# A change to a kernel

A Trainium2 kernel in Tile. Each change is traced through the code before it is run; then its result is given, and at the end why.

## The inputs

From the reference program:

~~~python
kernel_name = 'mk_gnn_resnorm_d2_gnn_r32_04fd47'
~~~

The reference program's inputs, by name, type and shape:

~~~text
x: float32 [3125, 128]
src: int32 [100000]
dst: int32 [100000]
edge_attr_16: float32 [100000, 16]
edge_type_4: int32 [100000]
L0_gnn_W: float32 [128, 128]
L0_gnn_b: float32 [128]
L1_gnn_rel_emb: float32 [4, 8]
L1_gnn_W_l: float32 [4, 128, 512]
L1_gnn_b_l: float32 [4, 512]
L1_gnn_W_r: float32 [4, 128, 512]
L1_gnn_b_r: float32 [4, 512]
L1_gnn_W_e: float32 [4, 24, 512]
L1_gnn_att: float32 [4, 4, 128]
L1_gnn_bias: float32 [4, 128]
L1_gnn_gate: float32 [4]
L1_gnn_g1: float32 [128]
L1_gnn_bt1: float32 [128]
L1_gnn_g2: float32 [128]
L1_gnn_bt2: float32 [128]
L1_gnn_Wf1: float32 [128, 256]
L1_gnn_bf1: float32 [256]
L1_gnn_Wf2: float32 [256, 128]
L1_gnn_bf2: float32 [128]
~~~

## The kernel

This version passes the check below. Parts that the changes do not touch are left out, as marked.

~~~python
from contextlib import ExitStack
import concourse.bass as bass
import concourse.tile as tile
from concourse import mybir
from concourse.bass import ds
from concourse.masks import make_identity
from concourse._compat import with_exitstack
F32 = mybir.dt.float32
I32 = mybir.dt.int32
U16 = mybir.dt.uint16
BF16 = mybir.dt.bfloat16
AF = mybir.ActivationFunctionType
OP = mybir.AluOpType
AX = mybir.AxisListType
ENG = mybir.EngineType
PSUM = bass.MemoryType.PSUM
DRAM = bass.MemoryType.DRAM
P = 128
N = 3125
E = 100000
F = 128
R = 4
H = 4
HC = H * F
DE = 16
DR = 8
NB = P - DE
NBLK = -(-N // NB)
NK = NBLK * R
EP = 125
EJ = E // EP
NCH = 4
CJ = EJ // NCH
NT = (E + NK * (P - 1)) // P
NTC = -(-NT // P)
PW = 2 + DE
TW = HC + H
BIG = 1.0e30
EPS = 1.0e-5
SLOPE = 0.2
# ... lines 41 to 43 left out
def general(ctx: ExitStack, tc: tile.TileContext, a, out):
    nc = tc.nc
    NLAST = N - (NBLK - 1) * NB
    consts = ctx.enter_context(tc.tile_pool(name="consts", bufs=1))
    dram = ctx.enter_context(tc.tile_pool(name="dram", bufs=1, space=DRAM))
# ... lines 49 to 53 left out
    def bcast(src, n, parts):
        return bass.AP(tensor=src.tensor, offset=src.offset, ap=[[0, parts], [1, n]])
    ident = consts.tile([P, P], F32, name="ident")
    make_identity(nc, ident)
    iota_nb = consts.tile([P, NB], F32, name="iota_nb")
    nc.gpsimd.iota(iota_nb, pattern=[[1, NB]], base=0, channel_multiplier=0,
                   allow_small_or_imprecise_dtypes=True)
    ones = consts.tile([P, P], F32, name="ones")
# ... lines 62 to 69 left out
    with tc.tile_pool(name="srt", bufs=1) as srt, tc.tile_pool(name="srt2", bufs=3) as srt2, \
            tc.tile_pool(name="srtp", bufs=1, space=PSUM) as srtp:
# ... lines 72 to 86 left out
        nc.gpsimd.iota(lt_i, pattern=[[1, EP]], base=0, channel_multiplier=-1)
        nc.vector.tensor_scalar(lt, lt_i, 0.0, None, op0=OP.is_gt)
        tcol = srt.tile([P, NTC], F32, name="tcol")
        nc.gpsimd.iota(tcol, pattern=[[P, NTC]], base=0, channel_multiplier=1,
                       allow_small_or_imprecise_dtypes=True)
# ... lines 92 to 100 left out
        nc.vector.scalar_tensor_tensor(key_b, blk, float(R), typ_i, op0=OP.mult, op1=OP.add)
# ... lines 102 to 137 left out
        base = srt.tile([EP, NCH, NK], F32, name="base")
# ... lines 139 to 168 left out
        for keep, of in ((keep0, blk_i), (keep1, key_f)):
# ... lines 170 to 196 left out
    edges = ctx.enter_context(tc.tile_pool(name="edges", bufs=1))
    sp = edges.tile([P, NT, PW], F32, name="sp")
    nc.sync.dma_start(sp, sorted_d.rearrange("(p t) w -> p t w", p=P))
    def src_of(t):
        return bass.IndirectOffsetOnAxis(ap=sp[:, t, 0:1].bitcast(I32), axis=0)
    h_all = edges.tile([NB, NBLK, F], F32, name="h_all")
    with tc.tile_pool(name="l0c", bufs=1) as l0c, tc.tile_pool(name="l0", bufs=4) as l0, \
            tc.tile_pool(name="l0p", bufs=4, space=PSUM) as l0p:
# ... lines 205 to 214 left out
        accp = l0.tile([NB, F + 1], F32, name="acc0")
# ... lines 216 to 225 left out
            acc = l0.tile([NB, F + 1], F32, name="acc0")
# ... lines 227 to 240 left out
    with tc.tile_pool(name="m0c", bufs=1) as m0c, tc.tile_pool(name="m0", bufs=3) as m0, \
            tc.tile_pool(name="m0p", bufs=2, space=PSUM) as m0p:
# ... lines 243 to 250 left out
            xb = m0.tile([NB, F], F32, name="xb")
# ... lines 252 to 282 left out
    l1c = ctx.enter_context(tc.tile_pool(name="l1c", bufs=1))
    wl = l1c.tile([F, R, TW], F32, name="wl")
# ... lines 285 to 289 left out
    with tc.tile_pool(name="tbc", bufs=1) as tbc, tc.tile_pool(name="tb", bufs=2) as tb, \
            tc.tile_pool(name="tbp", bufs=2, space=PSUM) as tbp:
        wr = tbc.tile([F, R, TW], F32, name="wr")
# ... lines 293 to 295 left out
        cw = tbc.tile([DR + 2, R, HC], F32, name="cw")
# ... lines 297 to 299 left out
        cr = tbc.tile([DR + 2, R], F32, name="cr")
# ... lines 301 to 303 left out
        cb = tbc.tile([NB, R, TW], F32, name="cb")
        for r in range(R):
            cp = tbp.tile([NB, HC], F32, name="xp")
# ... lines 307 to 309 left out
        def with_att(w, n):
            for r in range(R):
                tmp = tb.tile([P, HC], F32, name="tmp")
# ... lines 313 to 322 left out
        for b in range(NBLK):
            htp = tbp.tile([F, NB], F32, name="htp")
            nc.tensor.transpose(htp, h_all[:, b], ident[:NB, :NB])
            ht = tb.tile([F, NB], F32, name="ht")
            nc.scalar.activation(ht, htp, AF.Copy)
            row = tb.tile([NB, R, TW], F32, name="row")
            xa = tbp.tile([NB, R, H], F32, name="xa")
            for r in range(R):
                xp = tbp.tile([NB, HC], F32, name="xp")
# ... lines 332 to 336 left out
    with tc.tile_pool(name="at", bufs=3) as at, tc.tile_pool(name="atp", bufs=1, space=PSUM) as atp:
# ... lines 338 to 343 left out
        def stage_a(t):
# ... lines 345 to 349 left out
            k = nc.values_load(key_i[0:1, t:t + 1], engines=[ENG.SP], min_val=0, max_val=NK - 1,
                               skip_runtime_bounds_check_because="clamped when computed")
# ... lines 352 to 365 left out
        def stage_c(t):
            d = T[t]
            r = nc.values_load(rel_i[0:1, t:t + 1], engines=[ENG.PE, ENG.DVE], min_val=0, max_val=R - 1,
                               skip_runtime_bounds_check_because="masked when computed")
# ... lines 370 to 384 left out
        def stage_d(t):
# ... lines 386 to 389 left out
            tm = at.tile([NB, H], F32, name="tm")
# ... lines 391 to 394 left out
            me = at.tile([NB, H], F32, name="meff")
# ... lines 396 to 415 left out
        def stage_f(t):
# ... lines 417 to 420 left out
            dn = atp.tile([NB, H], F32, name="sm", bufs=2)
# ... lines 422 to 438 left out
    with tc.tile_pool(name="fc", bufs=1) as fc, tc.tile_pool(name="fw", bufs=1) as fw, \
            tc.tile_pool(name="fp", bufs=2, space=PSUM) as fp:
        def row(name, n, parts=NB):
# ... lines 442 to 472 left out
        for b in range(NBLK):
            ag = fw.tile([NB, R, TW], F32, name="ag")
            for r in range(R):
                k = b * R + r
                lk = nc.values_load(last1_i[0:1, k:k + 1], engines=[ENG.SP], min_val=0, max_val=NT,
                                    skip_runtime_bounds_check_because="a tile's index or NT by construction")
# ... lines 479 to 507 left out
            tmp = fw.tile([NB, F], F32, name="tmp")
# ... lines 509 to 513 left out
        for b in range(NBLK):
# ... lines 515 to 518 left out
            tp = fp.tile([F, NB], F32, name="hm")
# ... lines 520 to 555 left out
W = 12
WW = 16
UQ, UP = 80, 152
WA = 32
WQ = 64
# ... lines 561 to 566 stand in the diff
NP = 3200
NB2 = NP // P
NPW = NP + WQ
XW = HC + H
RW = 4 * P + 2
LO = -1.0e28
class Ordered:
    def __init__(self, tc, engine):
        self.tc, self.engine, self.last = tc, engine, None
    def __getattr__(self, name):
# ... lines 577 to 580 left out
                self.tc.add_manual_dep(ins.ins, self.last,
                                       mybir.DependencyInfo(mybir.DependencyClass.NoSync, mybir.DependencyReason.DATA),
                                       reason="order of issue")
            self.last = ins.ins.name
            return ins
# ... lines 586 to 591 stand in the diff
@with_exitstack
def gnn_kernel(ctx: ExitStack, tc: tile.TileContext, a, out):
    nc = tc.nc
    fp_ = ctx.enter_context(tc.tile_pool(name="flag", bufs=1))
    flag = fp_.tile([1, 1], I32, name="flag")
    windows(tc, a, out, flag)
    v = nc.values_load(flag[0:1, 0:1], min_val=0, max_val=1,
                       skip_runtime_bounds_check_because="a comparison's result")
# ... lines 600 to 602 left out
def windows(ctx: ExitStack, tc: tile.TileContext, a, out, flag):
    nc = tc.nc
    cst = ctx.enter_context(tc.tile_pool(name="cst", bufs=1))
    dram = ctx.enter_context(tc.tile_pool(name="fdram", bufs=1, space=DRAM))
    S = {}
    seg_d = S["seg_d"] = dram.tile([TT, P], BF16, name="seg_d")
    rm_d = S["rm_d"] = dram.tile([TT, RW], BF16, name="rm_d")
    fl_d = dram.tile([3, TT], F32, name="fl_d")
    eam_d = dram.tile([NQ, P, 512], F32, name="eam_d")
    xl_d = dram.tile([NP * R, XW], F32, name="xl_d")
    xr_d = dram.tile([NP * R * 2, HC], F32, name="xr_d")
# ... lines 614 to 620 stand in the diff
    tk = S["tk"] = cst.tile([16, 2 * TT], BF16, name="tk")
    ns2 = S["ns2"] = cst.tile([16, 2 * TT], BF16, name="ns2")
    iw = cst.tile([P, P], F32, name="iw")
    pid = cst.tile([P, 1], I32, name="pid")
# ... lines 625 to 631 stand in the diff
    make_identity(nc, ident)
    nc.gpsimd.iota(iw, pattern=[[1, P]], base=0, channel_multiplier=0, allow_small_or_imprecise_dtypes=True)
    nc.gpsimd.iota(pid, pattern=[[0, 1]], base=0, channel_multiplier=1)
    nc.gpsimd.iota(ir, pattern=[[1, R]], base=0, channel_multiplier=0, allow_small_or_imprecise_dtypes=True)
    def bcast(src, n, parts):
        return bass.AP(tensor=src.tensor, offset=src.offset, ap=[[0, parts], [1, n]])
    def of_tile(t, col):
        return bass.IndirectOffsetOnAxis(ap=col[:, t:t + 1], axis=0)
    xr_n = xr_d.rearrange("(n k) c -> n k c", k=2 * R)
    def node(t, eng):
        return nc.values_load(d0_i[0:1, t:t + 1], engines=[eng], min_val=0, max_val=N - 1,
                              skip_runtime_bounds_check_because="a node's number")
    def onehot8(pool, g, w, ve=nc.vector):
# ... lines 645 to 648 left out
    def ints(pool, name, op, v, op2=None, v2=None):
        t = pool.tile([P, 1], I32, name=name)
        nc.vector.tensor_scalar(t, pid, v, v2, op0=op, op1=op2) if op2 else \
            nc.vector.tensor_scalar(t, pid, v, None, op0=op)
        f = pool.tile([P, 1], F32, name=name + "f")
        nc.vector.tensor_copy(f, t)
# ... lines 655 to 664 stand in the diff
        with tc.tile_pool(name="pr", bufs=1) as pr, tc.tile_pool(name="prp", bufs=2, space=PSUM) as prp:
            n0 = (TC - 1) * TR * P
            full = (E - n0) // P
            def rows(name, key, pad, eng):
                t = pr.tile([TR, TC, P], I32, name=name)
                nc.vector.memset(t[:, TC - 1], pad)
# ... lines 671 to 676 left out
            def floats(name, t):
                f = pr.tile([TR, TC, P], F32, name=name)
                nc.vector.tensor_copy(f, t)
                return f
            def to_e(dst_t, f):
                for c0, c1 in ((0, 4), (4, TC)):
                    tp = prp.tile([P, 4, TR], F32, name="tp")
                    for c in range(c0, c1):
# ... lines 685 to 690 stand in the diff
            thr = pr.tile([1, NQ], F32, name="thr")
            nc.vector.memset(thr, 0.0)
# ... lines 693 to 706 stand in the diff
            for i, e in enumerate((0, P - 1)):
                fp_ = prp.tile([TC, TR], F32, name="fp_")
                nc.tensor.transpose(fp_, dst[:, :, e], ident[:TR, :TR])
                nc.vector.tensor_copy(fl[:, i], fp_)
            ti = pr.tile([TC, TR], F32, name="ti")
            nc.gpsimd.iota(ti, pattern=[[1, TR]], base=0, channel_multiplier=TR,
                           allow_small_or_imprecise_dtypes=True)
# ... lines 714 to 716 left out
            for k, t1 in ((2, 4 * UP), (4, 4 * UQ)):
                v0 = w0.rearrange("c (a k) -> c a k", k=k)
                df, mk = (kd[:, i].rearrange("c (a k) -> c a k", k=k) for i in range(2))
                nc.vector.tensor_scalar(kd[:, 1], ti, float(t1), None, op0=OP.is_lt)
                nc.vector.tensor_tensor(df, v0[:, :, 0:1].to_broadcast([TC, TR // k, k]), v0, op=OP.subtract)
                nc.vector.tensor_mul(df, df, mk)
                nc.vector.tensor_add(w0, w0, kd[:, 0])
            nc.sync.dma_start(fl_d.rearrange("i (c p) -> c i p", p=TR), fl)
            rfl = pr.tile([16, 3, TT], F32, name="rfl")
# ... lines 726 to 731 stand in the diff
            nc.vector.tensor_tensor(loc, dst, wt.unsqueeze(2).to_broadcast([TR, TC, P]), op=OP.subtract)
            to_e(loc_e, loc)
            lastt = E // P
            assert E - lastt * P == 32
            nc.vector.memset(loc_e[32:64, lastt:], -1.0)
# ... lines 737 to 745 stand in the diff
            nc.vector.scalar_tensor_tensor(seg, loc, float(R), typ, op0=OP.mult, op1=OP.add)
            nc.sync.dma_start(seg_d.rearrange("(c p) e -> p c e", p=TR), seg)
            rm = pr.tile([TR, TC, RW], BF16, name="rm")
            b, k, f, l = (rm[:, :, o:o + P] for o in (0, P + 2, 2 * P + 2, 3 * P + 2))
            nc.vector.memset(k[:, :, 0:1], 0.0)
            nc.vector.tensor_tensor(k[:, :, 1:], dst[:, :, 1:], dst[:, :, :P - 1], op=OP.is_equal)
# ... lines 752 to 755 left out
            nc.vector.tensor_tensor(src, dst, dst[:, :, 0:1].to_broadcast([TR, TC, P]), op=OP.is_equal)
            nc.vector.tensor_tensor(f, src, nsr.unsqueeze(2).to_broadcast([TR, TC, P]), op=OP.mult)
            nc.vector.tensor_tensor(l, dst, dst[:, :, P - 1:].to_broadcast([TR, TC, P]), op=OP.is_equal)
            nc.sync.dma_start(rm_d.rearrange("(c p) x -> p c x", p=TR), rm)
            nc.vector.tensor_tensor(src[:, :, 1:], dst[:, :, 1:], dst[:, :, :P - 1], op=OP.is_lt)
            nc.vector.tensor_reduce(bad[:TR, 0:1], src[:, :, 1:], AX.XY, OP.add)
# ... lines 762 to 781 stand in the diff
            nc.vector.tensor_scalar(flag, bs, 0.0, None, op0=OP.is_gt)
            lk = pr.tile([16, TT, 2], F32, name="lk")
            nc.vector.memset(lk[:, 0, 0:1], 0.0)
            nc.vector.tensor_tensor(lk[:, 1:, 0], rF[:, 1:], rL[:, :TT - 1], op=OP.is_equal)
            nc.vector.tensor_tensor(lk[:, :, 1], rF, rL, op=OP.is_equal)
            lkf = lk.rearrange("p t i -> p (t i)")
            nc.vector.tensor_scalar(tb[:, :2 * TT], lkf, 1.0, BIG, op0=OP.subtract, op1=OP.mult)
            nc.vector.memset(tb[:, 2 * TT:], -BIG)
            nc.vector.tensor_copy(tk, lkf)
            nsv = ns2.rearrange("p (t i) -> p t i", i=2)
            nc.vector.memset(nsv[:, :, 1], 1.0)
            nc.vector.tensor_scalar(nsv[:, :, 0], lk[:, :, 1], -1.0, 1.0, op0=OP.mult, op1=OP.add)
        with tc.tile_pool(name="m0c", bufs=1) as m0c, tc.tile_pool(name="l0", bufs=2) as l0, \
                tc.tile_pool(name="l0e", bufs=1) as l0e, tc.tile_pool(name="m0", bufs=2) as m0, \
# ... lines 796 to 803 stand in the diff
            def bank():
# ... lines 805 to 817 stand in the diff
                for i in range(2):
                    for r in range(R):
                        p0 = r * 2 * DE + i * DE
                        sp.dma_start(we[p0:p0 + DE], a["L1_gnn_W_e"][r, 0:DE, :])
                        sp.dma_start(attr[p0:p0 + DE], bcast(a["L1_gnn_att"][r], HC, DE))
                sp.dma_start(arow, a["L1_gnn_att"].rearrange("r h c -> (r h) c"))
            def load_table_weights():
                sp.dma_start(w0, a["L0_gnn_W"])
# ... lines 826 to 833 stand in the diff
                act.activation(weh, we, AF.Copy)
                ve.tensor_sub(wel, we, weh.bitcast(F32))
                ve.tensor_mul(attr, attr, we)
                v2 = l0e.tile([P, H], F32, name="v2")
                ve.tensor_reduce(v2, attr.rearrange("p (h c) -> p h c", h=H), AX.X, OP.add)
                ve.tensor_scalar(v2, v2, SLOPE, None, op0=OP.mult)
# ... lines 840 to 843 left out
                for i in range(2):
                    ve.tensor_copy(vw[:, i, 16 * i:16 * i + 16].rearrange("p (h r) -> p h r", r=R),
                                   v2.unsqueeze(2).to_broadcast([P, H, R]))
                    for h in range(H):
                        ve.tensor_scalar(attw[:, h, i, 16 * i + 4 * h:16 * i + 4 * h + 4],
                                         atp_.rearrange("p (r h) -> p h r", r=R)[:, h], 1.0 - SLOPE, None, op0=OP.mult)
            def places():
                fbv = fb.rearrange("p (u i) -> p u i", i=4)
                i4 = l0e.tile([P, 4], F32, name="i4")
                ve.tensor_scalar(i4, iw[:, :4], p5, None, op0=OP.is_equal)
                ve.tensor_scalar(rv, fbv[:, :, 0], -1.0, p31, op0=OP.mult, op1=OP.add)
# ... lines 855 to 930 stand in the diff
            def turned(u):
                mp, m = bank(), X.pop(("em", u))
                for q in range(4):
                    pe.transpose(mp[:, q], m[:, q].rearrange("p r x -> p (r x)"), ident)
                em = X["emt", u] = l0.tile([P, 4, P], F32R, name="emt", bufs=4)
                act.activation(em, mp, AF.Copy)
            def keep(u):
                sp.dma_start(eam_d[u], X.pop(("emt", u)).bitcast(F32).rearrange("p q e -> p (q e)"))
            def sums0(u):
                o = X.pop(("oh", u))
                sg = l0p.tile([P, F + 1], F32, name="sg")
                for i in range(4):
                    t = 4 * u + i
# ... lines 944 to 951 stand in the diff
            def out0(u):
                g, q = X.pop(("sgs", u)), X.pop(("ohq", u))
                fo = X["fo", u] = l0p.tile([P, 2, WQ], F32, name="fo")
                pe.matmul(fo[:, 0], g[:, :F], q, start=True, stop=True)
                pe.matmul(fo[:, 1], g[:, F:].to_broadcast([P, P]), q, start=True, stop=True)
# ... lines 957 to 963 stand in the diff
                d = {}
                def new(name, shape, bufs=3, dt=F32):
# ... lines 966 to 980 stand in the diff
                    z = new("z0", [P, F])
                    ve.scalar_tensor_tensor(z, mw[:, :F], dg, b0, op0=OP.mult, op1=OP.add)
                    ve.tensor_scalar_min(new("ng", [P, F]), z, 0.0)
                    ve.tensor_scalar(z, z, 0.0, -1.0, op0=OP.max, op1=OP.add)
                    ve.tensor_add(z, z, d["xb"])
# ... lines 986 to 993 left out
                def scaled():
                    mv = d["mv"]
                    ve.reciprocal(mv[:, 1:2], mv[:, 1:2])
                    ve.tensor_scalar(new("y0", [P, F]), d["z0"], mv[:, 0:1], mv[:, 1:2],
                                     op0=OP.subtract, op1=OP.mult)
                def turn():
                    sp.dma_start(h_d[b], d["y0"])
# ... lines 1001 to 1025 stand in the diff
                at_step(s + 3, "ve", stats)
# ... lines 1027 to 1064 stand in the diff
            tc.tile_pool(name="atp", bufs=1, space=PSUM) as atp:
        p64, p16 = ints(ac, "p64", OP.logical_shift_right, 1), ints(ac, "p16", OP.bitwise_and, 15)
        p4, pi = ints(ac, "p4", OP.bitwise_and, 3), ints(ac, "pi", OP.logical_shift_right, 5)
        pu = ints(ac, "pu", OP.logical_shift_right, 2, OP.bitwise_and, 4)
        ph = ints(ac, "ph", OP.logical_shift_right, 2, OP.bitwise_and, 3)
# ... lines 1070 to 1072 left out
        nc.vector.scalar_tensor_tensor(pqh, pq, float(H), ph, op0=OP.mult, op1=OP.add)
# ... lines 1074 to 1078 left out
        tps = atp.tile([16, P], F32, name="row", bufs=2)
# ... lines 1080 to 1096 left out
        RG, EG = 3, 2 * GT
# ... lines 1098 to 1105 left out
        Q, G = {}, {}
        pe, ve, act, pool, sp = (Ordered(tc, e) for e in (nc.tensor, nc.vector, nc.scalar, nc.gpsimd, nc.sync))
# ... lines 1108 to 1110 left out
        def load_rows(u):
# ... lines 1112 to 1114 left out
            d["sg"] = at.tile([P, 512], BF16, name="sg", bufs=3)
            sv = S["seg_d"][u * 4:u * 4 + 4, :]
            sp.dma_start(d["sg"], bass.AP(tensor=sv.tensor, offset=sv.offset, ap=[[0, P], [1, 512]]))
            if u % 2 == 0:
                g = G[u // 2] = {}
                g["rm"] = at.tile([P, RW], BF16, name="rm", bufs=5)
                rv_ = S["rm_d"][u * 4:u * 4 + 8, :]
# ... lines 1122 to 1132 left out
        def load(u):
            d = Q[u]
            d["xl"] = at.tile([P, 4, XW], F32, name="xl", bufs=10)
            for i in range(4):
                pool.indirect_dma_start(out=d["xl"][:, i], out_offset=None, in_=xl_d,
                                        in_offset=of_tile(u * 4 + i, S["xli_e"]))
# ... lines 1139 to 1169 left out
        def score_edges(u):
            d, g = Q[u], G[u // 2]
            if u % 2 == 0:
                g["row"] = atp.tile([P, P], F32, name="row", bufs=2)
# ... lines 1174 to 1186 left out
            ve.tensor_tensor_scan(m, b, d["row"], -BIG, op0=OP.add, op1=OP.max)
# ... lines 1188 to 1216 left out
        def ends_p(g):
            d = G[g]
            d["xp"] = atp.tile([16, GT, 4], F32, name="sm_p")
            pe.matmul(d["xp"], hrsel, d["x"], start=True, stop=True)
        def ends(g):
            xp = G[g]["xp"]
# ... lines 1223 to 1228 left out
        def joint(g):
            c0, n = g * 2 * GT, min(WJ, 2 * TT - g * 2 * GT)
            k0 = g % RG * EG
# ... lines 1232 to 1362 left out
    with tc.tile_pool(name="fc", bufs=1) as fc, tc.tile_pool(name="fw", bufs=3) as fw, \
            tc.tile_pool(name="fp", bufs=2, space=PSUM) as fp:
# ... lines 1365 to 1407 left out
            tmp = fw.tile([P, F], F32, name="tmp")
# ... lines 1409 to 1473 left out
~~~

## The check

Each version is built for the chip and then run in the instruction-level simulator with its race detector on. The run must end, and the outputs must be finite and agree with the reference within bounds. A version can fail by a data race, a semaphore race, a deadlock, NaN or inf, wrong values, a read of memory that it has not written, or a refusal by the build. The simulator fills memory that was never written with NaN and refuses most reads of bytes that still belong to an earlier tile. Tile gives a tile its slot at its first write; tiles of one tag take their slots in the order in which the code first writes them, while other ready work may be reordered; a deadlock over slots is found when the kernel is built. The race detector takes semaphore waits and drains, with what follows from them, as order. Queue order serves between TensorE's matmuls and transposes, except in the row-tile case below; on another engine it does not order a compute instruction's write after an earlier compute instruction's read, whatever the distance. It also counts as data races, when nothing orders them, two engines on one PSUM bank and 32-partition quadrant, reads included; two matmuls from different row tiles of one tiling mode into one bank and quadrant; and two Pool instructions in which different Q7 cores both read or both write the same 16 partitions, the cores being counted from each operand's start partition. A wait on an engine's compute instruction covers its earlier compute instructions. Most reads of SBUF or PSUM bytes last written under another tensor's name are refused, padding included.

## Change 1, to the kernel above

~~~diff
--- before.py
+++ after.py
@@ -561,6 +561,7 @@
 TT = 784
 TR = 112
 TC = TT // TR
+ER = 56
 GT = 8
 NGR = TT // GT
 NQ = TT // 4
@@ -586,6 +587,9 @@
         return issue
 def behind(b):
     return min(NQ, -(-int(TT * (P * (b + 1) / N) ** 0.5 + 6) // 4))
+UD, ND, SHI = 52, 240, NB2
+def counted(u):
+    return 8 if u < 24 else 12
 def windows_of(u):
     k = 4 if u < UQ else 2 if u < UP else 1
     return [(i, k) for i in range(0, 4, k)]
@@ -614,7 +618,7 @@
     h_d = dram.tile([NB2, P, F], F32, name="fh_d")
     ident = cst.tile([P, P], F32, name="f_ident")
     loc_e = cst.tile([P, TT], BF16, name="loc_e")
-    xli_e = S["xli_e"] = cst.tile([P, TT], I32, name="xli_e")
+    src_e = S["xli_e"] = cst.tile([P, TT], I32, name="src_e")
     typ_e = cst.tile([P, TT], BF16, name="typ_e")
     d0_i = S["d0_i"] = cst.tile([1, TT], I32, name="d0_i")
     tb = S["tb"] = cst.tile([16, 2 * TT + 1], BF16, name="tb")
@@ -625,7 +629,7 @@
     ir = cst.tile([P, R], F32, name="ir")
     attw = cst.tile([P, H, 2, WA], F32, name="attw")
     vw = cst.tile([P, 2, WA], F32, name="vw")
-    tng = cst.tile([P, TT, R], BF16, name="tng")
+    tm = tng = cst.tile([P, TT, R], BF16, name="tmr")
     rv = cst.tile([P, NQ], F32, name="rv")
     weh = cst.tile([P, HC], F32R, name="weh")
     wel = cst.tile([P, HC], F32R, name="wel")
@@ -655,10 +659,12 @@
         return f
     with tc.tile_pool(name="l0c", bufs=1) as l0c:
         acc0 = l0c.tile([P, 2, NPW], F32, name="acc0")
-        src_e = l0c.tile([P, TT], I32, name="src_e")
-        XG = 24
+        XG, TD = 24, 4 * UD
         xg = l0c.tile([P, XG, F + 1], F32, name="xg")
         nc.vector.memset(xg[:, :, F:], 1.0)
+        dc_i = l0c.tile([1, UD], I32, name="dc_i")
+        ic = l0c.tile([P, 12 * SHI], BF16, name="ic")
+        il = l0c.tile([P, P], BF16, name="il")
         pool = Ordered(tc, nc.gpsimd)
         def gather(t):
             pool.indirect_dma_start(out=xg[:, t % XG, :F], out_offset=None, in_=a["x"], in_offset=of_tile(t, src_e))
@@ -685,6 +691,9 @@
                         nc.tensor.transpose(tp[:, c - c0], f[:, c], ident[:TR, :TR])
                     nc.vector.tensor_copy(dst_t[:, c0 * TR:c1 * TR].rearrange("p (c t) -> p c t", t=TR),
                                           tp[:, :c1 - c0])
+            icf = pr.tile([P, 12 * SHI], F32, name="icf")
+            nc.gpsimd.iota(icf, pattern=[[1, 12 * SHI]], base=-200, channel_multiplier=0,
+                           allow_small_or_imprecise_dtypes=True)
             srci = rows("srci", "src", 0, nc.scalar)
             dsti = rows("dsti", "dst", N - 1, nc.sync)
             typi = rows("typi", "edge_type_4", R, nc.scalar)
@@ -693,14 +702,16 @@
             for b in range(NB2):
                 if behind(b) < NQ:
                     nc.vector.memset(thr[:, behind(b):behind(b) + 1], float(P * (b + 1)))
-            bad = pr.tile([P, 8], F32, name="bad")
+            bad = pr.tile([P, 11], F32, name="bad")
             nc.vector.memset(bad, 0.0)
             ones = pr.tile([P, 1], F32, name="ones")
             nc.vector.memset(ones, 1.0)
             nc.vector.memset(acc0, 0.0)
+            nc.vector.tensor_copy(ic, icf)
+            nc.vector.tensor_copy(il, iw)
             src = floats("src", srci)
             to_e(src_e, src)
-            for t in range(XG):
+            for t in range(TD, TD + XG):
                 gather(t)
             dst = floats("dst", dsti)
             fl = pr.tile([TC, 3, TR], F32, name="fl")
@@ -726,6 +737,7 @@
             nc.sync.dma_start(rfl.rearrange("p i t -> p (i t)"),
                               bass.AP(tensor=fl_d.tensor, offset=fl_d.offset, ap=[[0, 16], [1, 3 * TT]]))
             rF, rL, rB = (rfl[:, i] for i in range(3))
+            rF4, rL4 = (x[0:1].rearrange("p (u i) -> p u i", i=4) for x in (rF, rL))
             wt = prp.tile([TR, TC], F32, name="fp_")
             nc.tensor.transpose(wt, w0, ident[:TC, :TC])
             loc = pr.tile([TR, TC, P], F32, name="loc")
@@ -737,9 +749,9 @@
             nc.vector.memset(loc_e[64:, lastt:], -1.0)
             nc.vector.memset(loc_e[:, lastt + 1:], -1.0)
             nc.vector.tensor_copy(d0_i, rB[0:1])
+            nc.vector.tensor_scalar_min(dc_i, rF4[:, :UD, 0], float(ND - 1))
             typ = floats("typ", typi)
             to_e(typ_e, typ)
-            tm = l0c.tile([P, TT, R], BF16, name="tmr")
             nc.vector.tensor_tensor(tm, typ_e.unsqueeze(2).to_broadcast([P, TT, R]),
                                     ir.unsqueeze(1).to_broadcast([P, TT, R]), op=OP.is_equal)
             seg = pr.tile([TR, TC, P], BF16, name="seg")
@@ -762,20 +774,24 @@
             sj = pr.tile([1, TT], F32, name="sj")
             def count(j, n):
                 nc.vector.tensor_reduce(bad[0:1, j:j + 1], sj[:, :n], AX.X, OP.add)
-            rF4, rL4 = (x[0:1].rearrange("p (u i) -> p u i", i=4) for x in (rF, rL))
             for j, (w, x, y) in enumerate((
                     (W, rF[0:1], rL[0:1]), (WQ - WW + 1, rF4[:, :, 0], rF4[:, :, 3]),
                     (WW, rF4[:, :UQ, 0], rL4[:, :UQ, 3]), (WW, rF[0:1, 4 * UQ:4 * UP:2], rL[0:1, 4 * UQ + 1:4 * UP:2]))):
                 n = x.shape[1]
                 nc.vector.scalar_tensor_tensor(sj[:, :n], x, float(w - 1), y, op0=OP.add, op1=OP.is_lt)
                 count(1 + j, n)
+            for u0, u1, j in ((0, 24, 8), (24, UD, 9)):
+                nc.vector.scalar_tensor_tensor(sj[:, :u1 - u0], rF4[:, u0:u1, 0], float(counted(u0) - 1),
+                                               rL4[:, u0:u1, 3], op0=OP.add, op1=OP.is_lt)
+                count(j, u1 - u0)
+            nc.vector.tensor_scalar(bad[0:1, 10:11], rL[0:1, TD - 1:TD], float(ND - 1), None, op0=OP.is_gt)
             nc.vector.tensor_tensor(sj[:, :TT - 1], rF[0:1, 1:], rL[0:1, :TT - 1], op=OP.is_lt)
             count(5, TT - 1)
             nc.vector.tensor_tensor(sj[:, :NGR - 2], rF[0:1, 2 * GT::GT], rL[0:1, GT - 1:TT - 2 * GT:GT], op=OP.is_le)
             count(6, NGR - 2)
             nc.vector.tensor_tensor(sj[:, :NQ], rF4[:, :, 0], thr, op=OP.is_lt)
             count(7, NQ)
-            bp = prp.tile([1, 8], F32, name="bp", bufs=1)
+            bp = prp.tile([1, 11], F32, name="bp", bufs=1)
             nc.tensor.matmul(bp, ones, bad, start=True, stop=True)
             bs = pr.tile([1, 1], F32, name="bs")
             nc.vector.tensor_reduce(bs, bp, AX.X, OP.add)
@@ -796,8 +812,6 @@
                 tc.tile_pool(name="l0p", bufs=1, space=PSUM) as l0p, \
                 tc.tile_pool(name="m0p", bufs=1, space=PSUM) as m0p:
             pe, ve, act, sp = (Ordered(tc, e) for e in (nc.tensor, nc.vector, nc.scalar, nc.sync))
-            one = l0e.tile([1, 1], F32, name="one")
-            nc.vector.memset(one, 1.0)
             jobs = {}
             def at_step(s, eng, f):
                 jobs.setdefault((s, eng), []).append(f)
@@ -805,13 +819,20 @@
                 return l0p.tile([P, 4, P], F32, name="mp")
             we, attr = (m0.tile([P, HC], F32, name="xf") for _ in range(2))
             arow = l0e.tile([R * H, F], F32, name="arow")
-            fb = l0e.tile([P, TT], F32, name="fb")
             w0 = m0c.tile([F, F], F32, name="w0")
             b0 = m0c.tile([P, F], F32, name="b0")
             wl = m0c.tile([F, R, XW], F32, name="wl")
             wr = m0c.tile([F, R, HC], F32, name="wr")
-            cl = m0c.tile([P, R, XW], F32, name="cl")
-            cb = m0c.tile([P, R, HC], F32, name="cb")
+            fb = wl.rearrange("p r w -> p (r w)")[:, :TT]
+            cbl = m0c.tile([4, R, XW], F32R, name="cbl")
+            two = m0c.tile([4, 2, P], F32R, name="two")
+            ones = l0e.tile([P, P], F32, name="fones")
+            nc.vector.memset(ones, 1.0)
+            p2 = l0e.tile([4, 2], F32, name="p2")
+            nc.vector.tensor_scalar(p2[:, 0:1], pid[0:4], 2, None, op0=OP.is_lt)
+            nc.vector.tensor_scalar(p2[:, 1:2], pid[0:4], 2, None, op0=OP.is_ge)
+            for i in range(2):
+                nc.vector.tensor_scalar(two[:, i], ones[0:4], p2[:, i:i + 1], None, op0=OP.mult)
             cr = l0e.tile([DR + 1, R], F32, name="cr")
             nc.vector.memset(cr, 1.0)
             def load_edge_weights():
@@ -826,8 +847,6 @@
                 sp.dma_start(b0, bcast(a["L0_gnn_b"], F, P))
                 sp.dma_start(wl[:, :, :HC], a["L1_gnn_W_l"].rearrange("r f h -> f r h"))
                 sp.dma_start(wr, a["L1_gnn_W_r"].rearrange("r f h -> f r h"))
-                sp.dma_start(cl[:, :, :HC], bass.AP(tensor=a["L1_gnn_b_l"].tensor, offset=a["L1_gnn_b_l"].offset,
-                                                    ap=[[0, P], [HC, R], [1, HC]]))
                 with nc.allow_non_contiguous_dma(reason="32 values"):
                     sp.dma_start(cr[0:DR, :], a["L1_gnn_rel_emb"].rearrange("r d -> d r"))
             def edge_weights():
@@ -855,76 +874,94 @@
                 for i in range(4):
                     ve.scalar_tensor_tensor(rv, fbv[:, :, i], i4[:, i:i + 1], rv, op0=OP.mult, op1=OP.add)
             def rows_of_sources():
-                ve.tensor_scalar_min(xli_e, typ_e, float(R - 1))
-                ve.scalar_tensor_tensor(xli_e, src_e, R, xli_e, op0=OP.mult, op1=OP.add)
                 ve.tensor_scalar(tng, tm, 1.0, BIG, op0=OP.subtract, op1=OP.mult)
-            def linear_weights(r, w):
+                ve.tensor_scalar_min(typ_e, typ_e, float(R - 1))
+                ve.scalar_tensor_tensor(src_e, src_e, R, typ_e, op0=OP.mult, op1=OP.add)
+            def halves(r, p0, row):
+                n = row.shape[-1]
+                hi = m0.tile([1, 2, XW], F32R, name="xh")
+                act.activation(hi[:, 0, :n], row, AF.Copy)
+                ve.tensor_sub(hi[:, 1, :n], row, hi[:, 0, :n].bitcast(F32))
+                for i in range(2):
+                    sp.dma_start(cbl[p0 + i:p0 + i + 1, r, :n].bitcast(F32), hi[:, i, :n].bitcast(F32))
+            def linear_weights(r):
                 def f():
                     at_ = m0.tile([P, HC], F32, name="xf")
                     sp.dma_start(at_, bcast(a["L1_gnn_att"][r], HC, P))
-                    tmp = m0.tile([P, HC], F32, name="tmp", bufs=1)
-                    ve.tensor_mul(tmp, w[:, r, :HC], at_)
-                    ve.tensor_reduce(w[:, r, HC:XW], tmp.rearrange("p (h c) -> p h c", h=H), AX.X, OP.add)
-                    ve.tensor_scalar(w[:, r, HC:XW], w[:, r, HC:XW], SLOPE, None, op0=OP.mult)
+                    row = m0.tile([1, XW], F32, name="xlr", bufs=3)
+                    sp.dma_start(row[:, :HC], bcast(a["L1_gnn_b_l"][r], HC, 1))
+                    for w in (wl[:, r], row):
+                        n = w.shape[0]
+                        tmp = m0.tile([P, HC], F32, name="tmp", bufs=1)
+                        ve.tensor_mul(tmp[:n], w[:, :HC], at_[:n])
+                        ve.tensor_reduce(w[:, HC:XW], tmp[:n].rearrange("p (h c) -> p h c", h=H), AX.X, OP.add)
+                        ve.tensor_scalar(w[:, HC:XW], w[:, HC:XW], SLOPE, None, op0=OP.mult)
+                    halves(r, 0, row)
                 return f
             def constant(r):
                 def f():
                     cw = m0.tile([P, HC], F32, name="xf")[:DR + 1]
                     sp.dma_start(cw[0:DR], a["L1_gnn_W_e"][r, DE:DE + DR, :])
                     sp.dma_start(cw[DR:DR + 1], bcast(a["L1_gnn_b_r"][r], HC, 1))
-                    cp = bank().rearrange("p a b -> p (a b)")
-                    pe.matmul(cp, cr[:, r:r + 1].to_broadcast([DR + 1, P]), cw, start=True, stop=True)
-                    act.activation(cb[:, r], cp, AF.Copy)
+                    cp = bank().rearrange("p a b -> p (a b)")[0:1]
+                    pe.matmul(cp, cr[:, r:r + 1], cw, start=True, stop=True)
+                    halves(r, 2, cp)
                 return f
             p5, p31 = ints(l0e, "p5", OP.logical_shift_right, 5), ints(l0e, "p31", OP.bitwise_and, 31)
-            for i, f in enumerate([edge_weights, rows_of_sources] +
-                                  [linear_weights(r, w) for r in range(R) for w in (wl, cl)] +
+            for i, f in enumerate([edge_weights] +
+                                  [linear_weights(r) for r in range(R)] +
                                   [constant(r) for r in range(R)]):
-                at_step(4 + i, "ve", f)
+                at_step(3 + i, "ve", f)
             ees, erows = {}, {}
             def load_chunk(c):
-                rows = erows[c] = l0e.tile([TR, P * DE], F32, name="earow")
+                rows = erows[c] = l0e.tile([ER, P * DE], F32, name="earow")
                 v = a["edge_attr_16"].rearrange("e d -> (e d)")
                 w = P * DE
-                o = c * TR * w
-                full = min(TR, (E * DE - o) // w)
-                if full < TR:
+                o = c * ER * w
+                full = min(ER, (E * DE - o) // w)
+                if full < ER:
                     ve.memset(rows, 0.0)
                 sp.dma_start(rows[:full], v[o:o + full * w].rearrange("(p x) -> p x", x=w))
-                if full < TR:
+                if full < ER:
                     rest = E * DE - o - full * w
                     sp.dma_start(rows[full:full + 1, :rest],
                                  v[o + full * w:E * DE].rearrange("(q x) -> q x", q=1))
             def turn_chunk(c, k0):
                 if k0 == 0:
-                    ees[c] = l0.tile([P, TR, 2, DE], F32, name="ee")
+                    ees[c] = l0.tile([P, ER, 2, DE], F32, name="ee")
                 rv_, ee = erows[c].rearrange("p (e d) -> p d e", d=DE), ees[c]
-                tp = bank()[:, :, :TR]
+                tp = bank()[:, :, :ER]
                 for k in range(4):
-                    pe.transpose(tp[:, k], rv_[:, k0 + k], ident[:TR, :TR])
+                    pe.transpose(tp[:, k], rv_[:, k0 + k], ident[:ER, :ER])
                 hi = ee[:, :, 0, k0:k0 + 4]
                 tv = tp.rearrange("p k t -> p t k")
                 act.activation(hi.bitcast(F32R), tv, AF.Copy)
                 ve.tensor_sub(ee[:, :, 1, k0:k0 + 4], tv, hi)
-            QC = TR // 4
+            QC = ER // 4
+            NS = NQ - UD
+            def turned_by(s):
+                return min(NQ, (s + 1) * NQ // (NS - 4) + 1)
+            def step_of(u):
+                return next(s for s in range(NS) if turned_by(s) > u)
             load_chunk(0)
             sp.dma_start(fb, bcast(fl_d[2:3, :], TT, P))
+            places()
             load_edge_weights()
             load_table_weights()
             for k0 in range(0, DE, 4):
                 turn_chunk(0, k0)
-            for c in range(1, TC):
-                at_step(QC * (c - 1) + 3, "sp", lambda c=c: load_chunk(c))
+            for c in range(1, (TT // ER)):
+                at_step(step_of(QC * (c - 1) + 3), "sp", lambda c=c: load_chunk(c))
                 for k0 in range(0, DE, 4):
-                    at_step(QC * c - 9 + k0 // 2, "ve", lambda c=c, k0=k0: turn_chunk(c, k0))
+                    at_step(step_of(QC * c) - 7 + k0 // 4, "ve", lambda c=c, k0=k0: turn_chunk(c, k0))
             X = {}
             def onehot4(u):
                 o = X["oh", u] = l0.tile([P, 4, WA], F32, name="oh")
                 ve.tensor_tensor(o, loc_e[:, 4 * u:4 * u + 4].unsqueeze(2).to_broadcast([P, 4, WA]),
                                  iw[:, :WA].unsqueeze(1).to_broadcast([P, 4, WA]), op=OP.is_equal)
             def masked(u):
-                c, i0 = u // QC, u * 4 % TR
-                m = X["em", u] = l0.tile([P, 4, R, 2 * DE], F32, name="em", bufs=3)
+                c, i0 = u // QC, u * 4 % ER
+                m = X["em", u] = l0.tile([P, 4, R, 2 * DE], F32, name="em", bufs=4)
                 ev = ees[c][:, i0:i0 + 4].rearrange("p t s d -> p t (s d)")
                 ve.tensor_tensor(m, ev.unsqueeze(2).to_broadcast([P, 4, R, 2 * DE]),
                                  tm[:, u * 4:u * 4 + 4].unsqueeze(3).to_broadcast([P, 4, R, 2 * DE]), op=OP.mult)
@@ -944,8 +981,10 @@
                     pe.matmul(sg[i * WA:(i + 1) * WA], o[:, i], xg[:, t % XG], start=True, stop=True)
                     if t + XG < TT:
                         gather(t + XG)
+                X["sg", u] = sg
+            def out_copy(u):
                 g = X["sgs", u] = l0.tile([P, F + 1], F32, name="sgs")
-                act.activation(g, sg, AF.Copy)
+                act.activation(g, X.pop(("sg", u)), AF.Copy)
             def spread0(u):
                 q = X["ohq", u] = l0.tile([P, WQ], F32, name="ohq")
                 ve.tensor_scalar(q, iw[:, :WQ], rv[:, u:u + 1], None, op0=OP.is_equal)
@@ -957,7 +996,63 @@
             def add0(u):
                 n = node(4 * u, ENG.DVE)
                 ve.tensor_tensor(acc0[:, :, ds(n, WQ)], acc0[:, :, ds(n, WQ)], X.pop(("fo", u)), op=OP.add)
-            xl_v = xl_d.rearrange("(b p r) w -> b p (r w)", p=P, r=R)
+            A = l0e.tile([P, SHI, ND + 12], F32, name="A")
+            lo_f = l0e.tile([P, TD], F32, name="lo_f")
+            c_f = l0e.tile([P, TD], F32, name="c_f")
+            tmp_i = l0e.tile([P, TD], I32, name="tmp_i")
+            def count_columns():
+                ve.memset(A, 0.0)
+                ve.tensor_scalar(tmp_i, src_e[:, :TD], P - 1, None, op0=OP.bitwise_and)
+                ve.tensor_copy(lo_f, tmp_i)
+                ve.tensor_scalar(tmp_i, src_e[:, :TD], 7, None, op0=OP.logical_shift_right)
+                ve.tensor_copy(c_f, tmp_i)
+                for u0, u1 in ((0, 24), (24, UD)):
+                    c = c_f[:, 4 * u0:4 * u1]
+                    ve.tensor_scalar(c, c, float(counted(u0)), -200.0, op0=OP.mult, op1=OP.add)
+                ve.tensor_add(c_f, c_f, loc_e[:, :TD])
+            def count(u):
+                w = counted(u)
+                cn = l0p.tile([P, SHI, w], F32, name="dn")
+                for i in range(4):
+                    t = 4 * u + i
+                    ol = l0.tile([P, P], BF16, name="ol", bufs=4)
+                    ve.tensor_scalar(ol, il, lo_f[:, t:t + 1], None, op0=OP.is_equal)
+                    oc = l0.tile([P, SHI * w], BF16, name="oc", bufs=4)
+                    ve.tensor_scalar(oc, ic[:, :SHI * w], c_f[:, t:t + 1], None, op0=OP.is_equal)
+                    pe.matmul(cn.rearrange("p a b -> p (a b)"), ol, oc, start=(i == 0), stop=(i == 3))
+                X["cn", u] = cn
+            def count_add(u):
+                n = nc.values_load(dc_i[0:1, u:u + 1], engines=[ENG.DVE], min_val=0, max_val=ND - 1,
+                                   skip_runtime_bounds_check_because="a node's number, bounded")
+                v = A[:, :, ds(n, counted(u))]
+                ve.tensor_tensor(v, v, X.pop(("cn", u)), op=OP.add)
+            def x_block(b, s):
+                n = min(P, N - b * P)
+                xb = m0.tile([P, F], F32, name="xb", bufs=5)
+                if n < P:
+                    ve.memset(xb, 0.0)
+                sp.dma_start(xb[:n], a["x"][b * P:b * P + n, :])
+                return xb
+            def counted_sums(k):
+                if k == 0:
+                    X["dn"] = l0p.tile([P, 2, ND], F32, name="dn")
+                for i, w in enumerate((X.pop(("xc", k)), ones)):
+                    pe.matmul(X["dn"][:, i], w, A[:, k, :ND], start=(k == 0 and i == 0), stop=(k == SHI - 1 and i == 1),
+                              skip_group_check=True)
+                if k == SHI - 1:
+                    ve.tensor_tensor(acc0[:, :, :ND], acc0[:, :, :ND], X.pop("dn"), op=OP.add)
+            def x_load(k):
+                X["xc", k] = x_block(k, None)
+            C0 = 3
+            for u in range(UD):
+                at_step(C0 + u * 3 // 4, "count", u)
+            C1 = C0 + (UD - 1) * 3 // 4 + 2
+            for k in range(SHI):
+                at_step(C1 + k // 2 - 1, "sp", lambda k=k: x_load(k))
+                at_step(C1 + k // 2, "ve", lambda k=k: counted_sums(k))
+            C2 = C1 + SHI // 2 + 1
+            count_columns()
+            xl_v = xl_d.rearrange("(b p r) w -> b p r w", p=P, r=R)
             xr_v = xr_d.rearrange("(b p r s) w -> b p r (s w)", p=P, r=R, s=2)
             def block(b, s):
                 n = min(P, N - b * P)
@@ -966,15 +1061,12 @@
                     d[name] = m0.tile(shape, dt, name=name, bufs=bufs)
                     return d[name]
                 def take():
-                    xb = new("xb", [P, F])
-                    if n < P:
-                        ve.memset(xb, 0.0)
-                    sp.dma_start(xb[:n], a["x"][b * P:b * P + n, :])
+                    d["xb"] = x_block(b, s)
                     ve.tensor_copy(new("me", [P, 2, P], 2), acc0[:, :, b * P:(b + 1) * P])
                 def mean():
                     mw = m0p.tile([P, F + 1], F32, name="mw")
                     pe.matmul(mw[:, :F], d["me"][:, 0], w0, start=True, stop=True)
-                    pe.matmul(mw[:, F:], d["me"][0:1, 1], one, start=True, stop=True)
+                    pe.matmul(mw[:, F:], d["me"][0:1, 1], ones[0:1, 0:1], start=True, stop=True)
                     dg = new("dg", [P, 1])
                     ve.tensor_scalar_max(dg, mw[:, F:], 1.0)
                     ve.reciprocal(dg, dg)
@@ -1001,25 +1093,22 @@
                     htp = m0p.tile([P, F], F32, name="mw")
                     pe.transpose(htp, d["y0"], ident)
                     act.activation(new("ht", [P, F]), htp, AF.Copy)
-                def lin():
-                    xa = m0p.tile([P, R, H], F32, name="mw")
-                    for r in range(R):
-                        pe.matmul(xa[:, r], d["ht"], wl[:, r, HC:], start=True, stop=True)
-                    ve.tensor_add(new("xlr", [P, R, XW], 2)[:, :, HC:], xa, cl[:, :, HC:])
                 def table(r):
-                    xp = m0p.tile([P, HC], F32, name="xp", bufs=4)
-                    pe.matmul(xp, d["ht"], wl[:, r, :HC], start=True, stop=True)
-                    xq = m0p.tile([P, HC], F32, name="xp", bufs=4)
-                    pe.matmul(xq, d["ht"], wr[:, r], start=True, stop=True)
-                    ve.tensor_add(d["xlr"][:, r, :HC], xp, cl[:, r, :HC])
-                    d["xf", r] = m0.tile([P, HC], F32, name="xf")
-                    ve.tensor_add(d["xf", r], xq, cb[:, r])
-                    d["xh", r] = m0.tile([P, 2, HC], F32R, name="xh")
-                    act.activation(d["xh", r][:, 0], d["xf", r], AF.Copy)
-                def half(r):
-                    xh = d["xh", r]
-                    ve.tensor_sub(xh[:, 1], d["xf", r], xh[:, 0].bitcast(F32))
-                    sp.dma_start(xr_v[b][:, r], xh.bitcast(F32).rearrange("p s w -> p (s w)"))
+                    xp, xq = (m0p.tile([P, HC], F32, name="xp", bufs=3) for _ in range(2))
+                    xa = m0p.tile([P, H], F32, name="mw")
+                    for o, w, i, c in ((xp, wl[:, r, :HC], 0, cbl[:, r, :HC]), (xa, wl[:, r, HC:], 0, cbl[:, r, HC:]),
+                                       (xq, wr[:, r], 1, cbl[:, r, :HC])):
+                        pe.matmul(o, two[:, i], c, start=True, stop=False)
+                        pe.matmul(o, d["ht"], w, start=False, stop=True)
+                    xl = d["xl", r] = m0.tile([P, XW], F32, name="xlr", bufs=3)
+                    xh = d["xh", r] = m0.tile([P, 2, HC], F32R, name="xh")
+                    act.activation(xh[:, 0], xq, AF.Copy)
+                    act.activation(xl[:, :HC], xp, AF.Copy)
+                    act.activation(xl[:, HC:], xa, AF.Copy)
+                    ve.tensor_sub(xh[:, 1], xq, xh[:, 0].bitcast(F32))
+                def store(r):
+                    sp.dma_start(xl_v[b][:, r], d["xl", r])
+                    sp.dma_start(xr_v[b][:, r], d["xh", r].bitcast(F32).rearrange("p s w -> p (s w)"))
                 at_step(s, "ve", take)
                 at_step(s + 1, "ve", mean)
                 at_step(s + 2, "act", lambda: act.activation(d["ng"], d["ng"], AF.Exp))
@@ -1027,38 +1116,51 @@
                 at_step(s + 4, "act", lambda: act.activation(d["mv"][:, 1:2], d["mv"][:, 1:2], AF.Sqrt))
                 at_step(s + 5, "ve", scaled)
                 at_step(s + 6, "ve", turn)
-                at_step(s + 7, "ve", lin)
                 for r in range(R):
                     at_step(s + 7 + r, "ve", lambda r=r: table(r))
-                    at_step(s + 8 + r, "half", lambda r=r: half(r))
-                at_step(s + 12, "sp", lambda: sp.dma_start(xl_v[b], d["xlr"].rearrange("p r w -> p (r w)")))
+                    at_step(s + 8 + r, "sp", lambda r=r: store(r))
             for b in range(NB2):
-                block(b, behind(b) + 1)
-            places()
-            onehot4(0)
-            masked(0)
+                block(b, max(behind(b) - UD, C2 + 4 * b if b * P < ND else 0) + 1)
+            at_step(NS, "ve", rows_of_sources)
             last = max(s for s, _ in jobs)
+            for u in range(turned_by(0)):
+                masked(u)
+            onehot4(UD)
+            done = 0
             for s in range(last + 1):
-                for e in ("sp", "half"):
+                u = UD + s
+                for f in jobs.pop((s, "sp"), []):
+                    f()
+                if UD < u <= NQ:
+                    out_copy(u - 1)
+                new = list(range(done, turned_by(s))) if s < NS else []
+                for v in new:
+                    turned(v)
+                if UD < u <= NQ:
+                    out0(u - 1)
+                counts = jobs.pop((s, "count"), [])
+                if counts:
+                    count(counts[0])
+                if u + 1 < NQ:
+                    onehot4(u + 1)
+                done = max(done, turned_by(s)) if s < NS else done
+                if s + 1 < NS:
+                    for v in range(done, turned_by(s + 1)):
+                        masked(v)
+                for i, v in enumerate(counts):
+                    count_add(v)
+                    if i + 1 < len(counts):
+                        count(counts[i + 1])
+                if UD < u <= NQ:
+                    add0(u - 1)
+                for e in ("act", "ve"):
                     for f in jobs.pop((s, e), []):
                         f()
-                if s < NQ:
-                    turned(s)
-                if 0 < s <= NQ:
-                    keep(s - 1)
-                    out0(s - 1)
-                if s + 1 < NQ:
-                    onehot4(s + 1)
-                    masked(s + 1)
-                for e in ("ve", "act"):
-                    for f in jobs.pop((s, e), []):
-                        f()
-                if s < NQ:
-                    spread0(s)
-                if 0 < s <= NQ:
-                    add0(s - 1)
-                if s < NQ:
-                    sums0(s)
+                if u < NQ:
+                    spread0(u)
+                    sums0(u)
+                for v in new:
+                    keep(v)
     acc1 = ctx.enter_context(tc.tile_pool(name="ac1", bufs=1)).tile([P, NPW], F32, name="acc1")
     nc.vector.memset(acc1, 0.0)
     with tc.tile_pool(name="ac", bufs=1) as ac, tc.tile_pool(name="at", bufs=2) as at, \
~~~

### Trace

1. Hunks in order.
- Constants: `ER = 56`, `UD, ND, SHI = 52, 240, 25`, `counted(u)` 8 or 12.
- `src_e` moves to `cst` and doubles as `S["xli_e"]`; `tm` and `tng` become one tile.
- `l0c` gains `dc_i`, `ic` [128,300], `il`; `TD = 208`; first gathers start at `TD`.
- `bad`, `bp` widen to 11; new range tests.
- `fb` becomes a view of `wl`; `cl`, `cb` give way to `cbl` [4,R,516] and `two` [4,2,128], both F32R.
- `rows_of_sources` works in place, at step `NS`.
- `halves`, `linear_weights`, `constant` fill `cbl` by DMA.
- Edge chunks of 56 rows; `turned_by`, `step_of`; `em` bufs 4.
- `out_copy` split from `sums0`.
- New `A`, `count`, `count_add`, `counted_sums`, PSUM tag `dn`.
- `table` adds biases by matmul; `xp` bufs 3; `store`.
- Main loop rewritten.

2. PSUM banks. `l0p` (bufs 1): `mp`, `sg`, `fo`, `dn`; `m0p`: `mw`, `xp`×3. Total 8 of 8. `cn` is at most 25·12·4 = 1200 B and `dn` 2·240·4 = 1920 B, each under 2048. In `table`, `xp`, `xq`, `xa` are each read in the same call, so slots come back.

3. Schedule. NQ = 196, NS = 144, `turned_by(s)` = (s+1)·7//5 + 1: 2, 3, 5, 6, 8, 9; it reaches 196 at s = 139 (s = 138 gives 195). At most two new quads a step, so `em` and `emt` at four slots hold. C1 = 3 + 38 + 2 = 43, C2 = 56. Last count is at step 41; `count_add` pops each `cn` before the next `count`, and `dn` is first written at 43. `x_load(k)` at 42 + k//2, used one step later: four `xb` live of five.

4. Chunks. QC = 14, 14 chunks. Chunk 1: load at `step_of(3)` = 2, turns at `step_of(14)` − 7 = 9 − 7 = 2..5; "sp" jobs precede "ve" jobs in a step. Chunk 2: load at `step_of(17)` = 12 (turned_by(11) = 17, (12) = 19); `step_of(28)` = 19, turns 12..15. Chunk 13: `step_of(171)`: turned_by(121) = 171, (122) = 173, so 122; `step_of(182)`: turned_by(129) = 183, (128) = 181, so 129, turns from 122. A middle chunk, c = 3: load `step_of(31)` = 22 (turned_by(21) = 31); `step_of(42)` = 29 (turned_by(29) = 43, (28) = 41), turns from 22. The pattern repeats every five steps per seven quads, so load and first turn always coincide, load first. `ee` has two slots; chunk c−2 is fully masked ten steps earlier. Last chunk: (1600000 − 728·2048)//2048 = 53, rest 512, after a memset.

5. `fb` inside `wl`. The `fb` DMA writes flat columns 0..783; `places()` reads them; then `load_table_weights` overwrites `wl[:, :, :HC]`. Same tile, so Tile tracks the write after read. Columns 512..515 keep stale values until `tensor_reduce` writes `w[:, HC:XW]` at steps 4..7, long before `table`.

6. `cbl`. Rows 0,1 get n = 516 from `linear_weights`; rows 2,3 get n = 512 from `constant`:
`cp = bank().rearrange("p a b -> p (a b)")[0:1]` is [1,512], and
`sp.dma_start(cbl[p0 + i:p0 + i + 1, r, :n].bitcast(F32), hi[:, i, :n].bitcast(F32))`.
So `cbl[2:4, r, 512:516]` is written by neither call. No memset of `cbl` follows its `tile()` line, and the name is new, so the omitted lines of the passing code cannot write it. Is it read? In `table`:
`(xa, wl[:, r, HC:], 0, cbl[:, r, HC:])` with `pe.matmul(o, two[:, i], c, start=True, stop=False)`.
The moving operand spans all four partitions, columns 512..515. Rows 2,3 of `two[:, 0]` are 0, which the author leans on, but the bytes are still read. `m0c` opens after pool `pr` has closed, so these bytes either still belong to an earlier tile, a read the simulator refuses, or were never written and hold NaN. The check lists both as a read of memory not written. It occurs at the first `table(0)`, block 0: max(behind(0) − 52, 56) + 1 + 7; behind(0) = ceil(164/4) = 41, so step 64, on every schedule.

7. Build legality of new operands.
- `tensor_scalar(p2[:, 0:1], pid[0:4], 2, is_lt)`: partitions 0..3, I32 in, F32 out.
- `two` is written by VectorE as F32R; `wel`, also F32R, is written by `ve.tensor_sub`. `cbl` is filled through F32 views on both sides, so the SP DMA does not cast. Whether the builder demands a rounding producer for an F32R operand, the Trainium skill does not say; open.
- `ve.tensor_sub(hi[:, 1, :n], row, ...)` and `ve.tensor_sub(xh[:, 1], xq, ...)` take at most one PSUM input each.
- `tensor_add(c_f, c_f, loc_e)` accumulates in F32.
- `count_add` has one PSUM input and a register offset with n + 12 ≤ 251 < 252.
- `counted_sums`: `start` only at k = 0, i = 0. The Trainium skill, PSUM page, gives this idiom: the first matmul clears the bank's bits, and the second group overwrites its disjoint columns.
- `mw[:, F:]` uses `ones[0:1, 0:1]`, set by memset.

8. Row tiles. The bias matmul has K = 4 and is followed into the same bank by a K = 128 matmul. The first sits at row tile 0 and the second is of another tiling mode, so the stated race (different row tiles of one mode) does not match.

9. SBUF. `A` adds 25·252·4 = 25200 B; `cbl` 8256, `two` 1024. Removed: `cl` 8256, `cb` 8192, `fb` 3136, one `tm` 6272, one index tile 3136, half of `earow` rows (no bytes per partition), `ee` 2·14336 → 2·7168. Net growth is small; the total cannot be formed.

10. Count values. `ic` holds −200..99, exact in bf16. c = hi·w − 200 + loc, matched against column hi·w + loc; loc < w is guarded by `bad[8]`, `bad[9]`, the node range by `bad[10]`. `A` is cleared in `count_columns`. Block 1 (nodes 128..255) starts at 61, after the `acc0` add at step 55.

11. Gathers. The first 24 go to slots 208%24 = 16 onward, all 24 covered; `sums0(52)` reads t = 208..211. The last gather is issued at t = 759, quad 189, step 137. `rows_of_sources` rewrites `src_e` at step 144 and `tm` after the last `masked`, both on tracked tiles. The I32 and BF16 mix matches `op0=OP.mult, op1=OP.add` on exact small integers.

12. `xf` tag. `we`, `attr` fill both slots; `edge_weights` at step 3 reads them last, and `at_` is first written at step 4. The `atp_` lines are left out.

13. Weighing. Slots, banks and indices close. The fault in step 6 is certain on every schedule: the bias matmul for `xa` reads eight-by-R words of `cbl` that nothing wrote. A build refusal over F32R or space would come earlier but is not shown by printed lines. The forecast is a refused read of unwritten or stale memory, with NaN the second reading.

Verdict before the run: it reads memory that it has not written, or goes out of bounds (chance of passing: 5 in 100).

### Result

The version read memory that it had not written, or went out of bounds.

~~~text
RuntimeError: Attempt to read data for sbuf tensor cbl_379 (id: 57) accessed memory that's potentially conflicting with
  - dst_244 (line 684, id: 37)
~~~

## Trying a fix

Step 6 found it: `cbl_379` is read for `xa` at `cbl[2:4, r, 512:516]`, bytes last under `dst_244` for r = 0. Block 2, not block 0, reads first, at step 26. Only rows 0 and 1 carry that bias, so the contraction should name just those; a memset would only feed zeros.

~~~diff
--- before.py
+++ after.py
@@ -1097,7 +1097,7 @@
                     xp, xq = (m0p.tile([P, HC], F32, name="xp", bufs=3) for _ in range(2))
                     xa = m0p.tile([P, H], F32, name="mw")
-                    for o, w, i, c in ((xp, wl[:, r, :HC], 0, cbl[:, r, :HC]), (xa, wl[:, r, HC:], 0, cbl[:, r, HC:]),
+                    for o, w, i, c in ((xp, wl[:, r, :HC], 0, cbl[:, r, :HC]), (xa, wl[:, r, HC:], 0, cbl[0:2, r, HC:]),
                                        (xq, wr[:, r], 1, cbl[:, r, :HC])):
-                        pe.matmul(o, two[:, i], c, start=True, stop=False)
+                        pe.matmul(o, two[:c.shape[0], i], c, start=True, stop=False)
                         pe.matmul(o, d["ht"], w, start=False, stop=True)
                     xl = d["xl", r] = m0.tile([P, XW], F32, name="xlr", bufs=3)
~~~

Rows 0 and 1 of `cbl` are written over all 516 columns, and `two[:2, 0]` is one there, so `xa` keeps its bias. The other two operands read columns below 512, written in all four rows. No space, bank or slot is added, and both slices start at partition 0. The remaining risk is a second fault later in the run, hidden by this stop, such as a race or a value outside the bounds. Chance of passing: 82 in 100.

The patched version passed the check.

The pass confirms that the stale read is gone and that the build accepts a contraction over two partitions; the patched version was not run on a chip. The patch cures the fault. Columns 512..515 of rows 2 and 3 stay unwritten, but no printed line reads them now. It gives up nothing of the change. Having `constant` write those columns as well would be another place to mend.

## Why change 1 failed

The rule that decides is the check's: most reads of bytes last written under another tensor's name are refused, whatever the values are multiplied by. The message names two tensors and no instruction; the `xa` bias matmul is the only printed reader of those words. Before the change `xa` took its bias from `cl`, whose columns were all written on all 128 partitions.

On a chip (not run) rows 2 and 3 of `two[:, 0]` are 0 and the leftover values, `dst`'s among them, are finite numbers, so the product would be zero; only the checker objects under this layout, which nothing in the code guarantees.

The trace in hindsight. Step 6 decided it, with the right cause. Of its two readings the message confirms stale bytes, not NaN. Step 5's "at steps 4..7, long before `table`" holds, and step 13's "eight-by-R words" is 32, also right. Four details are false, and none changes the verdict. Step 6: the first `table(0)` is not block 0's at step 64. `behind(2)` is 70 and 2·128 is not below `ND`, so block 2 starts at 70 − 52 + 1 = 19 and its `table(0)` runs at step 26. Step 4: "ten steps earlier" is four steps before the slot is needed, since chunk 0's last quad, 13, is masked at step 8 and chunk 2 is turned from step 12. Step 3: the four live `xb` leave out block 5's, taken at step 48 and read at step 49, so five of five are live there. Step 9: its own figures add 34480 B and remove 43328 B, which is a drop and not "net growth". The first run settles the open doubts of steps 7 and 9: the build accepted the F32R operands and the space. Steps 8, 10 and 11 are supported by the patched version in the simulator only. Step 12 rested on left-out `atp_` lines. The trace named no second fault, and the patched version showed none.

To carry over. When a new tile is filled piecewise with rows of different widths and a matmul reads all its partitions, relying on zero weights to mask some, list the written ranges against the operand's range. A zero multiplier does not excuse reading bytes that the tile never wrote.
